# A change to a kernel

A Trainium2 kernel in raw Bass. Each change is traced through the code before it is run; then its result is given, and at the end why.

## The inputs

From the reference program:

~~~python
kernel_name = 'mk_lm_tower_d1_tok_ids256_r4_1c4cf9'
~~~

The reference program's inputs, by name, type and shape:

~~~text
x: int32 [8, 256]
L0_tok_byte_embed: float32 [64, 32]
L0_tok_channel_embed: float32 [4, 32]
L0_tok_start_token: float32 [32]
L0_tok_in_w: float32 [64, 32]
L0_tok_in_b: float32 [64]
L0_tok_conv_w: float32 [6, 64, 64, 3]
L0_tok_conv_b: float32 [6, 64]
L0_tok_pw_w: float32 [6, 64, 64]
L0_tok_pw_b: float32 [6, 64]
L0_tok_out1_w: float32 [64, 64]
L0_tok_out1_b: float32 [64]
L0_tok_out2_w: float32 [64, 64]
L0_tok_out2_b: float32 [64]
L0_attn_Q: float32 [8, 64, 64]
L0_attn_E: float32 [8, 64, 64]
L0_ffn_ln1_w: float32 [64]
L0_ffn_ln2_w: float32 [64]
L0_ffn_wq: float32 [64, 64]
L0_ffn_wk: float32 [32, 64]
L0_ffn_wv: float32 [32, 64]
L0_ffn_wo: float32 [64, 64]
L0_ffn_router_w: float32 [8, 64]
L0_ffn_w1: float32 [8, 170, 64]
L0_ffn_w2: float32 [8, 64, 170]
L0_ffn_w3: float32 [8, 170, 64]
~~~

## The kernel

This version passes the check below. Parts that the changes do not touch are left out, as marked.

~~~python
import concourse.bass as bass
from concourse import mybir
from contextlib import ExitStack
import numpy as np
B, T, C, V, EMB = 8, 256, 64, 64, 32
LAYERS, TAPS, PAD = 6, 3, 64
HEADS = 8
NH, NKV, HD = 4, 2, 16
NE, HID, MAIN = 8, 170, 128
REM = HID - MAIN
PAIRS, TILES, P = 4, 16, 128
CH = NE + NE // 2
NEG = -1e30
ATT_SCALE, FFN_SCALE, HH_SCALE = 64.0, 16.0, 4.0
def tower(nc, x, tcn_w, tcn_b, out2_b, emb, in_b, attn_q, attn_e, qkv_w, wo_t, ln1, ln2, router,
          w1m, w1r, w3m, w3r, w2m, w2r, cos_t, sin_t, out):
    f32, f16, bf16, i32 = mybir.dt.float32, mybir.dt.float16, mybir.dt.bfloat16, mybir.dt.int32
    ALU = mybir.AluOpType
    ACT = mybir.ActivationFunctionType
    AX = mybir.AxisListType.X
    NBLK = 3 * LAYERS + LAYERS + 2
    ctx = ExitStack()
    with ctx:
        def sb(name, shape, dt=f32):
            return ctx.enter_context(nc.sbuf_tensor(name, shape, dt))
        def sem(name):
            return ctx.enter_context(nc.semaphore(name))
        bank = [ctx.enter_context(nc.psum_tensor(f"bank{i}", [P, 512], f32)) for i in range(8)]
        NW, NX = NBLK * P, 4 * (PAD + T)
# ... lines 30 to 54 left out
        L = sb("L", [P, TILES, V])
# ... lines 56 to 60 left out
        s2 = sb("s2", [P, 2, 4, 2, V])
        shl = sb("shl", [P, 2, 4, 4, V], f16)
# ... lines 63 to 65 left out
        sTs = sb("sTs", [P, TILES, P], f16)
# ... lines 67 to 71 left out
        RING = 6
# ... lines 73 to 84 left out
        NWO = NH * C + NH
# ... lines 86 to 118 left out
        ge = sqr[:, 0, :, :].rearrange("p a (i j) -> p a i j", j=NE)
        gt = sqr[:, 1, :, :].rearrange("p a (i j) -> p a i j", j=NE)
        lowidx = sb("lowidx", [P, NE, NE])
        gate = sb("gate", [P, TILES, NE])
        sil = qT[:, :, 3, :]
        moe = qst[:, :, :, :, :, :].rearrange("p a b c d e -> p (a b c d e)")[:, 0:4 * 2 * NE * C].bitcast(f32) \
            .rearrange("p (a e c) -> p a e c", a=4, e=NE)
        fin = L
        names = ["ld_tok", "ld_emb", "ld_tcn0", "ld_tcn1", "ld_attn", "ld_ffn", "ld_w1", "ld_w3", "ld_w2", "stored",
                 "gchain", "consts", "memz", "bd_zero", "vchain", "embc_ready", "table_ps", "table_ready",
                 "onehot_ready", "emb_ps", "x_ready", "conv_ps", "hid_ready", "out_gelu", "pw_ps", "pw_gelu", "out1_ps",
                 "logits_ps", "logits_read", "lsub_ready", "exp_ready", "lsum_ready", "ln_ready", "var_ready", "rstd_ready",
                 "s_ready", "shl_ready", "h_ready", "tr32_ps", "tr16_ps", "sTs_ready", "twice_ready", "bdT_ready", "bdS_ready",
                 "M_ps", "M_ready", "q_ps", "q_ready", "om_ps", "om_ready", "o_ps", "o_ready", "o_high", "o_low", "e_ps", "h2_ready",
                 "var2_ready", "rstd2_ready", "q1_ready", "rinv_ready", "hr_ready", "hsplit_ready", "trh_ps", "hTs_ready",
                 "qkv_ps", "rope_ready", "parts2_ready", "v_ready", "split_ready", "stk_ps", "stk_ready", "p1_ps", "max_ready",
                 "nms_ready", "nmT_ps", "nmT_ready", "p2_ps", "exp2_ready", "y_ps", "y_ready", "yT_ps", "yT_ready",
                 "wo_ps", "x2_ready", "ym_ready", "ss_ready", "r2_ready", "fs_ready", "fsplit_ready", "trf_ps", "fTs_ready",
                 "rt_ps", "rexp_in", "rexp_ready", "gate_ready", "a_ps", "b_ps", "sil_ready", "hh_ready", "w2_ps",
                 "mix_ready", "fin_ready", "wts_ready", "w1cast", "w2_scaled", "w2_cast", "hx_ready", "hi_ready", "lo_ready", "wt_zero_low", "wt_zero_high"]
        S = {n: sem(n) for n in names}
        QKV_BANK = (5, 5, 2, 0)
        STACK_B = {(0, 0): 6, (0, 1): 7, (2, 1): 8, (2, 2): 9, (3, 0): 10, (3, 1): 11, (4, 1): 12, (4, 2): 13,
                   (5, 0): 14, (5, 1): 15}
        GATE_STEPS = ((6, 7, 8), (12, 13, 14), (36, 37, 38), (39, 46, 47))
        def stack_bank(g):
            return g % 2 if g < 6 else 1
        block = ctx.enter_context(nc.Block())
        def xrows(half):
            return x[4 * half:4 * half + 4, 0:T - 1]
# ... lines 149 to 202 left out
        def _(pool):
            n = [0]
            def link(ins):
                n[0] += 1
                ins.then_inc(S["gchain"], 1)
                pool.wait_ge(S["gchain"], n[0])
            made = [0]
            def const(ins):
                made[0] += 1
                ins.then_inc(S["consts"], 1)
                pool.wait_ge(S["consts"], made[0])
# ... lines 214 to 255 left out
            def split(dst, src, ready):
                link(nc.gpsimd.tensor_copy(dst[:, :, 0, :], src))
                nc.gpsimd.tensor_tensor(dst[:, :, 1, :], src, dst[:, :, 0, :], ALU.subtract).then_inc(S[ready], 1)
            def inverse_root(dst, src, p, before, ready):
                g4 = slice(4 * p, 4 * p + 4)
                pool.wait_ge(S[before], p + 1)
                nc.gpsimd.tensor_tensor(stat[:, dst, g4], stat[:, src, g4], neghalf[:, 0:4], ALU.pow) \
                    .then_inc(S[ready], 1)
            def variance_root(p):
                inverse_root(4, 3, p, "var_ready", "rstd_ready")
            def first_split(p):
                pool.wait_ge(S["s_ready"], p + 1)
                if p >= 2:
                    pool.wait_ge(S["M_ps"], p - 1)
                split(shl[:, p % 2, :, 1:3, :], s2[:, p % 2, :, 0, :], "shl_ready")
            def first_h(p):
                g4 = slice(4 * p, 4 * p + 4)
                pool.wait_ge(S["ln_ready"], 1)
                nc.gpsimd.tensor_tensor(h[:, g4, :], L[:, g4, :], stat[:, 1, g4].unsqueeze(2)
                                        .to_broadcast([P, 4, V]), ALU.subtract).then_inc(S["h_ready"], 1)
            def variance2_root(p):
                inverse_root(12, 11, p, "var2_ready", "rstd2_ready")
            def square2_root(p):
                inverse_root(6, 5, p, "q1_ready", "rinv_ready")
            def second_split(p):
                pool.wait_ge(S["hr_ready"], p + 1)
                if p:
                    pool.wait_ge(S["trh_ps"], p)
                split(shlB[:, :, :, :], hrB[:, :, :], "hsplit_ready")
            def third_root(p):
                inverse_root(8, 7, p, "ss_ready", "r2_ready")
            def third_split(p):
                pool.wait_ge(S["fs_ready"], p + 1)
                if p >= 2:
                    pool.wait_ge(S["trf_ps"], p - 1)
                split(shl[:, p % 2, :, 1:3, :], s2[:, p % 2, :, 0, :], "fsplit_ready")
            def head_sum(b):
                pool.wait_ge(S["ym_ready"], 2 * b + 2)
                m = ym[:, b % 2, :, :, :]
                link(nc.gpsimd.tensor_tensor(m[:, :, 0:2, :], m[:, :, 0:2, :], m[:, :, 2:4, :], ALU.add))
                link(nc.gpsimd.tensor_tensor(m[:, :, 0, :], m[:, :, 0, :], m[:, :, 1, :], ALU.add))
                nc.gpsimd.tensor_tensor(x2[:, 2 * b:2 * b + 2, :], m[:, :, 0, :], xf[:, 2 * b:2 * b + 2, :],
                                        ALU.add).then_inc(S["x2_ready"], 1)
                pool.wait_ge(S["x2_ready"], b + 1)
            def both_rows(p):
                g4 = slice(4 * p, 4 * p + 4)
                nc.gpsimd.tensor_tensor(hx[:, g4, :], h[:, g4, :], x2[:, g4, :], ALU.add).then_inc(S["hx_ready"], 1)
                pool.wait_ge(S["hx_ready"], p + 1)
            def low_part(u):
                v, i = u // 3, u % 3
                pool.wait_ge(S["hi_ready"], u + 1)
                if v >= 3:
                    pool.wait_ge(S["w2_ps"], 4 * (v - 2))
                nc.gpsimd.tensor_tensor(hhx[:, v % 3, 1, i, :], hh[:, u % RING, :], hhx[:, v % 3, 0, i, :],
                                        ALU.subtract).then_inc(S["lo_ready"], 1)
                pool.wait_ge(S["lo_ready"], u + 1)
            pool.wait_ge(S["w2_scaled"], 2)
            for i, (dst, src) in enumerate(((w2h, w2s), (w2xh, w2x))):
                link(nc.gpsimd.tensor_copy(dst[:, 0, :, :], src))
                nc.gpsimd.tensor_tensor(dst[:, 1, :, :], src, dst[:, 0, :, :], ALU.subtract).then_inc(S["w2_cast"], 1)
                pool.wait_ge(S["w2_cast"], i + 1)
            variance_root(0)
            first_split(0)
            variance_root(1)
            def pair_parts(p):
                pool.wait_ge(S["rope_ready"], 1)
                pool.wait_ge(S["stk_ps"], 4 * (p - 1))
                r6 = rope[:, :, :].rearrange("p a (n e) -> p a n e", e=HD)
                t6 = rot[:, :, :].rearrange("p a (n e) -> p a n e", e=HD)
                d_ = qst[:, p % 2, :, :, :, :]
                q_, k_ = slice(0, 4), slice(4, 6)
                link(nc.gpsimd.tensor_copy(d_[:, :, :, 0, :], r6))
                link(nc.gpsimd.tensor_tensor(t6, r6, d_[:, :, :, 0, :], ALU.subtract))
                link(nc.gpsimd.tensor_copy(d_[:, :, q_, 3, :], t6[:, :, q_, :]))
                link(nc.gpsimd.tensor_copy(d_[:, :, k_, 1, :], t6[:, :, k_, :]))
                link(nc.gpsimd.tensor_tensor(d_[:, :, q_, 5, :], t6[:, :, q_, :], d_[:, :, q_, 3, :], ALU.subtract))
                link(nc.gpsimd.tensor_tensor(d_[:, :, k_, 2, :], t6[:, :, k_, :], d_[:, :, k_, 1, :], ALU.subtract))
                for i, (heads, dst, src) in enumerate(((q_, 1, 0), (q_, 2, 0), (q_, 4, 3), (k_, 3, 0), (k_, 5, 0),
                                                       (k_, 4, 1))):
                    nc.gpsimd.tensor_copy(d_[:, :, heads, dst, :], d_[:, :, heads, src, :]) \
                        .then_inc(S["parts2_ready"], 1)
                    pool.wait_ge(S["parts2_ready"], i + 1)
            def low_rows(g):
                pool.wait_ge(S["o_high"], g + 1)
                nc.gpsimd.tensor_tensor(oTx[:, g % 2, 1, :, :], oT[:, g % 2, :, :], oTx[:, g % 2, 0, :, :],
                                        ALU.subtract).then_inc(S["o_low"], 1)
                pool.wait_ge(S["o_low"], g + 1)
            for g in range(TILES):
# ... lines 344 to 346 left out
                if s == 0 and p + 1 < PAIRS:
                    first_split(p + 1)
                if g == 4:
                    first_h(0)
# ... lines 351 to 383 left out
        def _(act):
            def conv_gelu(l, p):
                act.wait_ge(S["conv_ps"], PAIRS * l + p + 1)
                if l:
                    act.wait_ge(S["pw_ps"], PAIRS * (l - 1) + p + 1)
                nc.scalar.activation(hid1[:, p, :], bank[p][:, 0:T], ACT.Gelu,
                                     bias=bt[:, l:l + 1]).then_inc(S["hid_ready"], 1)
            def pw_gelu(l, p):
                act.wait_ge(S["pw_ps"], PAIRS * l + p + 1)
                if l:
                    act.wait_ge(S["x_ready"], PAIRS * l + p + 1)
                nc.scalar.activation(hid2[:, p, :], bank[4 + p][:, 0:T], ACT.Gelu,
                                     bias=bt[:, LAYERS + l:LAYERS + l + 1]).then_inc(S["pw_gelu"], 1)
            def out_gelu(p):
                act.wait_ge(S["out1_ps"], p + 1)
                nc.scalar.activation(hid1[:, p, :], bank[p][:, 0:T], ACT.Gelu,
                                     bias=bt[:, 2 * LAYERS:2 * LAYERS + 1]).then_inc(S["out_gelu"], 1)
            act.wait_ge(S["ld_tcn0"], 64)
            for l in range(LAYERS - 1):
# ... lines 403 to 419 left out
            def exponentials(p):
                act.wait_ge(S["lsub_ready"], p + 1)
                if p >= 2:
                    act.wait_ge(S["lsum_ready"], p - 1)
                nc.scalar.activation(ex[:, p % 2, :, :], L[:, 4 * p:4 * p + 4, :], ACT.Exp) \
                    .then_inc(S["exp_ready"], 1)
            def chunk_rows(p):
                act.wait_ge(S["s_ready"], p + 1)
                act.wait_ge(S["consts"], 9)
                for src in range(2):
                    for dst in range(2):
                        sq = slice(64 * src, 64 * src + 64)
                        dq = slice(64 * dst, 64 * dst + 64)
                        o = bdS[dq, 8 * p:8 * p + 8, dq].rearrange("p (a cc) i -> p a cc i", cc=2)[:, :, src, :]
                        r = nc.scalar.copy(o, s2[sq, p % 2, :, dst, :])
                r.then_inc(S["bdS_ready"], 1)
            def rows_twice(p):
                act.wait_ge(S["shl_ready"], p + 1)
                nc.scalar.copy(shl[:, p % 2, :, 0:4:3, :], shl[:, p % 2, :, 1:3, :]) \
                    .then_inc(S["twice_ready"], 1)
            def turned_rows(p):
                act.wait_ge(S["tr32_ps"], p + 1)
                for hf in range(2):
                    q = slice(64 * hf, 64 * hf + 64)
                    r = nc.scalar.copy(bdT[q, 8 * p:8 * p + 8, q], bank[0][q, :].rearrange("p (a u) -> p a u", u=64))
                r.then_inc(S["bdT_ready"], 1)
                act.wait_ge(S["tr16_ps"], p + 1)
                nc.scalar.copy(sTs[:, 4 * p:4 * p + 4, :].rearrange("p a b -> p (a b)"),
                               bank[1][:, 0:256].bitcast(f16)).then_inc(S["sTs_ready"], 1)
            def outer_out(p):
                act.wait_ge(S["M_ps"], p + 1)
                for hf in range(2):
                    q = slice(64 * hf, 64 * hf + 64)
                    r = nc.scalar.copy(bdM[q, 2 * p:2 * p + 2, :, q],
                                       bank[1][q, 0:384].rearrange("p (b k j) -> p b k j", b=2, k=3))
                r.then_inc(S["M_ready"], 1)
            def q_out(p, a):
                act.wait_ge(S["q_ps"], 4 * p + a + 1)
                if p >= 2:
                    act.wait_ge(S["o_ps"], 4 * (p - 1))
                nc.scalar.mul(qT[:, p % 2, a, :], bank[2 + a % 2][:, :], 1.0 / ATT_SCALE).then_inc(S["q_ready"], 1)
            def o_out(g):
                act.wait_ge(S["o_ps"], g + 1)
                if g >= 2:
                    act.wait_ge(S["o_low"], g - 1)
                nc.scalar.mul(oT[:, g % 2, :, :].rearrange("p a (cc t) -> p cc a t", cc=2),
                              bank[6][:, :].rearrange("p (cc a t) -> p cc a t", cc=2, a=4), 1.0 / ATT_SCALE) \
                    .then_inc(S["o_ready"], 1)
                act.wait_ge(S["o_ready"], g + 1)
                if g >= 2:
                    act.wait_ge(S["e_ps"], g - 1)
                nc.scalar.copy(oTx[:, g % 2, 0, :, :], oT[:, g % 2, :, :]).then_inc(S["o_high"], 1)
            def h_rows(p):
                act.wait_ge(S["trh_ps"], p + 1)
                nc.scalar.copy(hTs[:, 4 * p:4 * p + 4, :].rearrange("p a b -> p (a b)"),
                               bank[QKV_BANK[p]][:, 0:256].bitcast(f16)).then_inc(S["hTs_ready"], 1)
            def stacked(g):
                act.wait_ge(S["stk_ps"], g + 1)
                nc.scalar.copy(qkT[:, g, :, :].rearrange("p a b -> p (a b)"),
                               bank[stack_bank(g)][0:96, 0:384].bitcast(bf16)).then_inc(S["stk_ready"], 1)
            chunk_rows(0)
            turned_rows(0)
            rows_twice(0)
            outer_out(0)
            for a in range(4):
                q_out(0, a)
            exponentials(0)
            exponentials(1)
            for g in range(TILES):
                p, s = g // 4, g % 4
                if s == 3 and p + 1 < PAIRS:
                    q_out(p + 1, 3)
                o_out(g)
                if g == 2:
                    exponentials(2)
                    exponentials(3)
                if g == 3:
                    act.wait_ge(S["lsum_ready"], PAIRS)
                    nc.scalar.activation(stat[:, 1, :], stat[:, 0, :], ACT.Ln).then_inc(S["ln_ready"], 1)
                if s == 0 and p + 1 < PAIRS:
                    chunk_rows(p + 1)
                if s == 0 and p >= 2:
                    h_rows(p - 2)
                if s == 1 and p + 1 < PAIRS:
                    rows_twice(p + 1)
                    turned_rows(p + 1)
                if s == 2 and p + 1 < PAIRS:
                    outer_out(p + 1)
                    for a in range(3):
                        q_out(p + 1, a)
                if p == PAIRS - 1:
                    stacked(s)
            def probs(b, u):
                act.wait_ge(S["p2_ps"], 3 * b + u + 1)
                if b >= 2:
                    act.wait_ge(S["y_ps"], b - 1)
                nc.scalar.activation(pT[:, b % 2, u, :], bank[5 + (3 * b + u) % 2][:, :],
                                     ACT.Exp).then_inc(S["exp2_ready"], 1)
            def y_rows(b):
                act.wait_ge(S["y_ps"], b + 1)
                if b >= 2:
                    act.wait_ge(S["wo_ps"], 2 * b - 2)
                nc.scalar.copy(yT[:, b % 2, :], bank[7][:, 0:T]).then_inc(S["yT_ready"], 1)
            def f_rows(p, b_):
                act.wait_ge(S["trf_ps"], p + 1)
                nc.scalar.copy(fTs[:, 4 * p:4 * p + 4, :].rearrange("p a b -> p (a b)"),
                               bank[b_][:, 0:256].bitcast(f16)).then_inc(S["fTs_ready"], 1)
            def router_exp(p):
                act.wait_ge(S["rexp_in"], p + 1)
                nc.scalar.activation(lg[:, p, :, :], lg[:, p, :, :], ACT.Exp).then_inc(S["rexp_ready"], 1)
# ... lines 530 to 550 left out
            def high_part(u):
                v, i = u // 3, u % 3
                act.wait_ge(S["hh_ready"], u + 1)
                if v >= 3:
                    act.wait_ge(S["w2_ps"], 4 * (v - 2))
                nc.scalar.copy(hhx[:, v % 3, 0, i, :], hh[:, u % RING, :]).then_inc(S["hi_ready"], 1)
# ... lines 557 to 576 left out
        def _(dve):
            n = [0]
            def link(ins):
                n[0] += 1
                ins.then_inc(S["vchain"], 1)
                dve.wait_ge(S["vchain"], n[0])
            V_ = nc.vector
# ... lines 584 to 604 left out
            for p in range(PAIRS):
                dve.wait_ge(S["emb_ps"], p + 1)
                V_.tensor_copy(Xp[:, p, PAD + 1:PAD + T], bank[p][:, 1:T]).then_inc(S["x_ready"], 1)
            def residual(l, p):
                dve.wait_ge(S["pw_gelu"], PAIRS * l + p + 1)
                dve.wait_ge(S["conv_ps"], PAIRS * l + p + 1)
                V_.tensor_tensor(Xp[:, p, PAD:PAD + T], Xp[:, p, PAD:PAD + T], hid2[:, p, :], ALU.add) \
                    .then_inc(S["x_ready"], 1)
            def split16(hi, lo, src, scale, scratch):
                link(V_.tensor_scalar(scratch, src, scale, None, ALU.mult))
                link(V_.tensor_copy(hi, scratch))
                link(V_.tensor_tensor(lo, scratch, hi, ALU.subtract))
            def weights_setup(stage):
# ... lines 618 to 631 left out
                elif stage in (2, 3):
                    dve.wait_ge(S["ld_w1" if stage == 2 else "ld_w3"], 64)
                    dst = w1h if stage == 2 else w3h
                    link(V_.tensor_scalar(w1s[:, :, :], w1s[:, :, :], lns[:, 1:2], FFN_SCALE, ALU.mult, ALU.mult))
# ... lines 636 to 647 left out
            def bc4(ap):
                return ap.unsqueeze(2).to_broadcast([P, 4, V])
            def logits_out(p):
                g4 = slice(4 * p, 4 * p + 4)
                dve.wait_ge(S["logits_ps"], p + 1)
                (V_.tensor_tensor(L[:, g4, :].rearrange("p (hf tt) v -> p tt hf v", hf=2),
                                      bank[4 + p][:, 0:256].rearrange("p (tt hf v) -> p tt hf v", tt=2, hf=2),
                                      b2bc[:, :].unsqueeze(1).unsqueeze(1).to_broadcast([P, 2, 2, V]), ALU.add)
                 .then_inc(S["logits_read"], 1))
            def ln0_a(p):
                g4 = slice(4 * p, 4 * p + 4)
                dve.wait_ge(S["logits_read"], p + 1)
                link(V_.tensor_reduce(stat[:, 2, g4], L[:, g4, :], AX, ALU.max))
                V_.tensor_tensor(L[:, g4, :], L[:, g4, :], bc4(stat[:, 2, g4]), ALU.subtract) \
                    .then_inc(S["lsub_ready"], 1)
                dve.wait_ge(S["lsub_ready"], p + 1)
            def centre(p, src, c_, q_, at, ready):
                g4 = slice(4 * p, 4 * p + 4)
                link(V_.tensor_reduce(stat[:, 2, g4], src, AX, ALU.add))
                link(V_.scalar_tensor_tensor(c_, bc4(stat[:, 2, g4]), -1.0 / V, src, ALU.mult, ALU.add))
                link(V_.tensor_tensor(q_, c_, c_, ALU.mult))
                link(V_.tensor_reduce(stat[:, 9, g4], q_, AX, ALU.add))
                V_.tensor_scalar(stat[:, at, g4], stat[:, 9, g4], 1.0 / V, 1e-5, ALU.mult, ALU.add) \
                    .then_inc(S[ready], 1)
            def ln0_b(p):
                centre(p, L[:, 4 * p:4 * p + 4, :], cen[:, p % 2], sqr[:, p % 2], 3, "var_ready")
            def exp_sum(p):
                dve.wait_ge(S["exp_ready"], p + 1)
                V_.tensor_reduce(stat[:, 0, 4 * p:4 * p + 4], ex[:, p % 2, :, :], AX, ALU.add) \
                    .then_inc(S["lsum_ready"], 1)
            def ln0_c(p):
                g4 = slice(4 * p, 4 * p + 4)
                dve.wait_ge(S["rstd_ready"], p + 1)
                if p >= 2:
                    dve.wait_ge(S["shl_ready"], p - 1)
                    dve.wait_ge(S["M_ps"], p - 1)
                    dve.wait_ge(S["bdS_ready"], p - 1)
                V_.tensor_tensor(s2[:, p % 2, :, :, :], cen[:, p % 2, :, :].unsqueeze(2).to_broadcast([P, 4, 2, V]),
                                 stat[:, 4, g4].unsqueeze(2).unsqueeze(2).to_broadcast([P, 4, 2, V]), ALU.mult) \
                    .then_inc(S["s_ready"], 1)
            def mask_omega(g):
                dve.wait_ge(S["om_ps"], g + 1)
                if g >= 2:
                    dve.wait_ge(S["o_ps"], g - 1)
                V_.tensor_tensor(om[:, g % 2, :].rearrange("p (a t) -> p a t", t=64),
                                 bank[4][:, :].rearrange("p (a t) -> p a t", t=64),
                                 trimul[:, :].unsqueeze(1).to_broadcast([P, 8, 64]), ALU.mult) \
                    .then_inc(S["om_ready"], 1)
            def ln2_a(p):
                g4 = slice(4 * p, 4 * p + 4)
                dve.wait_ge(S["e_ps"], 4 * p + 4)
                dve.wait_ge(S["h_ready"], p + 1)
                V_.tensor_tensor(h[:, g4, :], h[:, g4, :], bank[7][:, 0:256].rearrange("p (a c) -> p a c", a=4),
                                 ALU.add).then_inc(S["h2_ready"], 1)
                dve.wait_ge(S["h2_ready"], p + 1)
            def ln2_b(p):
                if p:
                    dve.wait_ge(S["hr_ready"], p)
                centre(p, h[:, 4 * p:4 * p + 4, :], cenB[:, :, :], sqrB[:, :, :], 11, "var2_ready")
            def ln2_c(p):
                g4 = slice(4 * p, 4 * p + 4)
                dve.wait_ge(S["rstd2_ready"], p + 1)
                link(V_.tensor_tensor(xf[:, g4, :], cenB[:, :, :], bc4(stat[:, 12, g4]), ALU.mult))
                link(V_.tensor_tensor(stat[:, 10, g4], stat[:, 12, g4], stat[:, 12, g4], ALU.mult))
                link(V_.tensor_tensor(stat[:, 10, g4], stat[:, 10, g4], stat[:, 9, g4], ALU.mult))
                V_.tensor_scalar(stat[:, 5, g4], stat[:, 10, g4], 1.0 / V, 1e-6, ALU.mult, ALU.add) \
                    .then_inc(S["q1_ready"], 1)
            def ln2_d(p):
                g4 = slice(4 * p, 4 * p + 4)
                dve.wait_ge(S["rinv_ready"], p + 1)
                if p:
                    dve.wait_ge(S["hsplit_ready"], p)
                V_.tensor_tensor(hrB[:, :, :], xf[:, g4, :], bc4(stat[:, 6, g4]), ALU.mult) \
                    .then_inc(S["hr_ready"], 1)
# ... lines 722 to 729 left out
                    def half(ap, k):
                        return ap.rearrange("p a (n two e) -> p a n two e", two=2, e=8)[:, :, :, k, :]
# ... lines 732 to 741 left out
            def exact_parts(p):
                if p >= 2:
                    dve.wait_ge(S["stk_ps"], 4 * (p - 1))
                r6 = rope[:, :, :].rearrange("p a (n e) -> p a n e", e=HD)
                t6 = rot[:, :, :].rearrange("p a (n e) -> p a n e", e=HD)
                d_ = qst[:, p % 2, :, :, :, :]
                link(V_.tensor_copy(d_[:, :, :, 0, :], r6))
                link(V_.tensor_tensor(t6, r6, d_[:, :, :, 0, :], ALU.subtract))
                link(V_.tensor_copy(d_[:, :, 0:4, 3, :], t6[:, :, 0:4, :]))
                link(V_.tensor_copy(d_[:, :, 4:6, 1, :], t6[:, :, 4:6, :]))
            def exact_parts_end(p):
                t6 = rot[:, :, :].rearrange("p a (n e) -> p a n e", e=HD)
                d_ = qst[:, p % 2, :, :, :, :]
                V_.tensor_tensor(d_[:, :, 0:4, 5, :], t6[:, :, 0:4, :], d_[:, :, 0:4, 3, :], ALU.subtract)
                V_.tensor_tensor(d_[:, :, 4:6, 2, :], t6[:, :, 4:6, :], d_[:, :, 4:6, 1, :], ALU.subtract)
                V_.tensor_copy(d_[:, :, 0:4, 1, :], d_[:, :, 0:4, 0, :])
                V_.tensor_copy(d_[:, :, 0:4, 2, :], d_[:, :, 0:4, 0, :])
                V_.tensor_copy(d_[:, :, 0:4, 4, :], d_[:, :, 0:4, 3, :])
                V_.tensor_copy(d_[:, :, 4:6, 3, :], d_[:, :, 4:6, 0, :])
                V_.tensor_copy(d_[:, :, 4:6, 5, :], d_[:, :, 4:6, 0, :])
                n_split = min(p, 2) + 1
                V_.tensor_copy(d_[:, :, 4:6, 4, :], d_[:, :, 4:6, 1, :]).then_inc(S["split_ready"], 1)
                dve.wait_ge(S["split_ready"], n_split)
            dve.wait_ge(S["ld_tcn1"], 48)
            residual(LAYERS - 1, 0)
            residual(LAYERS - 1, 1)
            residual(LAYERS - 1, 2)
            logits_out(0)
            ln0_a(0)
            residual(LAYERS - 1, 3)
            ln0_b(0)
            logits_out(1)
            ln0_c(0)
            logits_out(2)
            logits_out(3)
            ln0_a(1)
            ln0_b(1)
            ln0_a(2)
            ln0_a(3)
            dve.wait_ge(S["consts"], 6)
            for g in range(TILES):
                p, s = g // 4, g % 4
                mask_omega(g)
                if g == 0:
                    exp_sum(0)
                    exp_sum(1)
# ... lines 788 to 808 left out
            def row_max(b):
                for u in range(3):
                    dve.wait_ge(S["p1_ps"], 3 * b + u + 1)
                    g, h0, nh = (2 * b, 0, 4) if u == 0 else (2 * b + 1, 2 * (u - 1), 2)
                    V_.tensor_reduce(nmx[:, g, h0:h0 + nh],
                                     bank[3 + (3 * b + u) % 2][:, :].rearrange("p (n s) -> p n s", n=nh),
                                     AX, ALU.max, negate=True).then_inc(S["max_ready"], 1)
                dve.wait_ge(S["max_ready"], 3 * b + 3)
                src, d_, r_ = nmx[:, 2 * b:2 * b + 2, :], nms[:, b % 2, :, :, :], nmr[:, b % 2, :, :]
# ... lines 818 to 821 left out
                link(V_.tensor_copy(d_[:, :, :, 1], r_))
                V_.tensor_tensor(d_[:, :, :, 2], r_, d_[:, :, :, 1], ALU.subtract).then_inc(S["nms_ready"], 1)
            def max_out(b):
                dve.wait_ge(S["nmT_ps"], b + 1)
                if b >= 2:
                    dve.wait_ge(S["p2_ps"], 3 * b - 3)
                V_.tensor_copy(nmT[:, b % 2, :, :].rearrange("p a b -> p (a b)"),
                               bank[0][0:3 * NH, 0:P].bitcast(bf16)).then_inc(S["nmT_ready"], 1)
            def share(g):
                b = g // 2
                dve.wait_ge(S["wo_ps"], g + 1)
                if b >= 2:
                    dve.wait_ge(S["x2_ready"], b - 1)
                link(V_.reciprocal(rec[:, g, :], bank[2][:, NH * C:NWO]))
                V_.tensor_tensor(ym[:, b % 2, g % 2, :, :], bank[2][:, 0:NH * C].rearrange("p (n c) -> p n c", n=NH),
                                 rec[:, g, :].unsqueeze(2).to_broadcast([P, NH, C]), ALU.mult) \
                    .then_inc(S["ym_ready"], 1)
            def rms_square(p):
                g4 = slice(4 * p, 4 * p + 4)
                dve.wait_ge(S["x2_ready"], 2 * p + 2)
                link(V_.tensor_tensor(sqr[:, p % 2, :, :], x2[:, g4, :], x2[:, g4, :], ALU.mult))
                link(V_.tensor_reduce(stat[:, 10, g4], sqr[:, p % 2, :, :], AX, ALU.add))
                V_.tensor_scalar(stat[:, 7, g4], stat[:, 10, g4], 1.0 / C, 1e-6, ALU.mult, ALU.add) \
                    .then_inc(S["ss_ready"], 1)
            def rms_rows(p):
                g4 = slice(4 * p, 4 * p + 4)
                dve.wait_ge(S["r2_ready"], p + 1)
                if p >= 2:
                    dve.wait_ge(S["fsplit_ready"], p - 1)
                V_.tensor_tensor(s2[:, p % 2, :, 0, :], x2[:, g4, :], bc4(stat[:, 8, g4]), ALU.mult) \
                    .then_inc(S["fs_ready"], 1)
            def b8(ap):
                return ap.unsqueeze(2).to_broadcast([P, 4, NE])
            def router_in(p):
                g4 = slice(4 * p, 4 * p + 4)
                dve.wait_ge(S["rt_ps"], p + 1)
                l_ = lg[:, p, :, :]
                ps = bank[(1, 1, 7, 4)[p]][:, 0:4 * NE].rearrange("p (a e) -> p a e", a=4)
                link(V_.tensor_reduce(stat[:, 10, g4], ps, AX, ALU.max))
                link(V_.tensor_tensor(l_, ps, b8(stat[:, 10, g4]), ALU.subtract))
                V_.tensor_scalar(l_, l_, 1.0 / FFN_SCALE, None, ALU.mult).then_inc(S["rexp_in"], 1)
            def ranks(p):
                dve.wait_ge(S["rexp_ready"], p + 1)
                l_ = lg[:, p, :, :]
                e_i = l_.unsqueeze(3).to_broadcast([P, 4, NE, NE])
                e_j = l_.unsqueeze(2).to_broadcast([P, 4, NE, NE])
                low = lowidx[:, :, :].unsqueeze(1).to_broadcast([P, 4, NE, NE])
                link(V_.tensor_tensor(gt[:, :, :, :], e_j, e_i, ALU.is_gt))
                link(V_.tensor_tensor(ge[:, :, :, :], e_j, e_i, ALU.is_ge))
                link(V_.tensor_tensor(ge[:, :, :, :], ge[:, :, :, :], low, ALU.mult))
            def ranks_end(p):
                g4 = slice(4 * p, 4 * p + 4)
                link(V_.tensor_tensor(ge[:, :, :, :], ge[:, :, :, :], gt[:, :, :, :], ALU.max))
                link(V_.tensor_reduce(gate[:, g4, :], ge[:, :, :, :], AX, ALU.add))
            def gates(p):
                g4 = slice(4 * p, 4 * p + 4)
                l_ = lg[:, p, :, :]
                link(V_.scalar_tensor_tensor(gate[:, g4, :], gate[:, g4, :], 1.5, l_, ALU.is_lt, ALU.mult))
                link(V_.tensor_reduce(stat[:, 10, g4], l_, AX, ALU.add))
                link(V_.tensor_reduce(stat[:, 9, g4], gate[:, g4, :], AX, ALU.add))
                link(V_.scalar_tensor_tensor(stat[:, 9, g4], stat[:, 10, g4], 1e-9, stat[:, 9, g4], ALU.mult, ALU.add))
                link(V_.reciprocal(stat[:, 10, g4], stat[:, 9, g4]))
                V_.scalar_tensor_tensor(gate[:, g4, :], gate[:, g4, :], 1.0 / (HH_SCALE * FFN_SCALE),
                                        b8(stat[:, 10, g4]), ALU.mult, ALU.mult) \
                    .then_inc(S["gate_ready"], 1)
                dve.wait_ge(S["gate_ready"], p + 1)
# ... lines 888 to 919 left out
            def mix(g):
                dve.wait_ge(S["w2_ps"], 16 * (g // 4) + 12 + g % 4 + 1)
                V_.tensor_tensor(moe[:, g % 4, :, :], bank[4 + g % 4][:, :].rearrange("p (e c) -> p e c", e=NE),
                                 gate[:, g, :].unsqueeze(2).to_broadcast([P, NE, C]), ALU.mult) \
                    .then_inc(S["mix_ready"], 1)
            def reduce_rows(g):
                dve.wait_ge(S["mix_ready"], g + 1)
                dve.wait_ge(S["hx_ready"], PAIRS)
                link(V_.tensor_reduce(fin[:, g, :], moe[:, g % 4, :, :].rearrange("p e c -> p c e"), AX, ALU.add))
                V_.tensor_tensor(fin[:, g, :], fin[:, g, :], hx[:, g, :], ALU.add).then_inc(S["fin_ready"], 1)
# ... lines 930 to 962 left out
        def _(pe):
            def mm(out_, l_, r_, a, z, skip=False):
                return nc.tensor.matmul(out_, l_, r_, start=a, stop=z, skip_group_check=skip)
# ... lines 966 to 973 left out
            def conv(l, p):
                pe.wait_ge(S["x_ready"], PAIRS * l + p + 1)
                if l:
                    pe.wait_ge(S["hid_ready"], PAIRS * (l - 1) + p + 1)
                for k in range(TAPS):
                    at = PAD - (TAPS - 1 - k) * 2 ** l
                    r = mm(bank[p][:, 0:T], Wt[:, (TAPS + 1) * l + k, :], Xp[:, p, at:at + T], k == 0, k == TAPS - 1)
                r.then_inc(S["conv_ps"], 1)
            def pointwise(l, p):
                pe.wait_ge(S["hid_ready"], PAIRS * l + p + 1)
                if l:
                    pe.wait_ge(S["pw_gelu"], PAIRS * (l - 1) + p + 1)
                mm(bank[4 + p][:, 0:T], Wt[:, (TAPS + 1) * l + TAPS, :], hid1[:, p, :], True, True) \
                    .then_inc(S["pw_ps"], 1)
            def out1(p):
                pe.wait_ge(S["x_ready"], PAIRS * LAYERS + p + 1)
                mm(bank[p][:, 0:T], Wt[:, NBLK - 2, :], Xp[:, p, PAD:PAD + T], True, True) \
                    .then_inc(S["out1_ps"], 1)
            def logits(p):
                pe.wait_ge(S["out_gelu"], p + 1)
                for tt in range(2):
                    r = mm(bank[4 + p][:, P * tt:P * tt + P], hid1[:, p, P * tt:P * tt + P], Wt[:, NBLK - 1, :],
                           True, True)
                r.then_inc(S["logits_ps"], 1)
            for l in range(LAYERS - 1):
# ... lines 999 to 1006 left out
                for p in range(PAIRS):
                    pointwise(l, p)
            l = LAYERS - 1
            conv(l, 0)
            conv(l, 1)
# ... lines 1012 to 1025 left out
            def prep(p):
                pe.wait_ge(S["s_ready"], p + 1)
                pe.wait_ge(S["consts"], 3)
                if p == 0:
                    pe.wait_ge(S["out_gelu"], 2)
                else:
                    pe.wait_ge(S["bdT_ready"], p)
                    pe.wait_ge(S["M_ready"], p)
                for a in range(4):
                    r = nc.tensor.transpose(bank[0][:, P * a:P * a + P],
                                            s2[:, p % 2, a, :, :].rearrange("p a b -> p (a b)"), identf[:, :])
                r.then_inc(S["tr32_ps"], 1)
                pe.wait_ge(S["shl_ready"], p + 1)
                for a in range(4):
                    r = nc.tensor.transpose(bank[1][:, 64 * a:64 * a + 64].bitcast(f16),
                                            shl[:, p % 2, a, 1:3, :].rearrange("p a b -> p (a b)"), ident16[:, :])
                r.then_inc(S["tr16_ps"], 1)
            def outer_sums(p):
                pe.wait_ge(S["sTs_ready"], p + 1)
                pe.wait_ge(S["twice_ready"], p + 1)
                for hf in range(2):
                    for k in range(3):
                        o = bank[1][:, 64 * (3 * hf + k):64 * (3 * hf + k) + 64]
                        parts = [(2 * hf, 64 if k == 0 else P)] + ([(2 * hf + 1, 64)] if k == 2 else [])
                        prods = [(a, rows, x_, w_) for a, rows in parts for x_, w_ in ((0, 0), (0, 1), (1, 0))]
                        for i, (a, rows, x_, w_) in enumerate(prods):
                            r = mm(o, shl[0:rows, p % 2, a, 2 * x_:2 * x_ + 2, :].rearrange("p a b -> p (a b)"),
                                   shl[0:rows, p % 2, a, 1 + w_, :], i == 0, i == len(prods) - 1)
                r.then_inc(S["M_ps"], 1)
            def query(p, a):
                if p == 0 and a == 0:
                    pe.wait_ge(S["wts_ready"], 1)
                    pe.wait_ge(S["out_gelu"], PAIRS)
                if 4 * p + a >= 2:
                    pe.wait_ge(S["q_ready"], 4 * p + a - 1)
                rhs = sTs[:, 4 * p:4 * p + 4, :].rearrange("p a b -> p (a b)")
                for w in range(2):
                    r = mm(bank[2 + a % 2][:, :], qwh[:, w, a, :], rhs, w == 0, w == 1)
                r.then_inc(S["q_ps"], 1)
            def omega(g):
                p = g // 4
                pe.wait_ge(S["q_ready"], 4 * p + 4)
                pe.wait_ge(S["bdT_ready"], p + 1)
                if g == 0:
                    pe.wait_ge(S["logits_read"], 1)
                if g >= 1:
                    pe.wait_ge(S["om_ready"], g)
                for cc in range(2):
                    t0 = P * (g % 4) + 64 * cc
                    r = mm(bank[4][:, 256 * cc:256 * cc + 256].rearrange("p (a t) -> p a t", a=4),
                           bdT[:, 2 * g + cc, :], qT[:, p % 2, :, t0:t0 + 64], True, True)
                r.then_inc(S["om_ps"], 1)
            def attend(g):
                p = g // 4
                pe.wait_ge(S["om_ready"], g + 1)
                pe.wait_ge(S["bdS_ready"], p + 1)
                pe.wait_ge(S["M_ready"], p + 1)
                if g == 0:
                    pe.wait_ge(S["logits_read"], 3)
                if g >= 1:
                    pe.wait_ge(S["o_ready"], g)
                for cc in range(2):
                    k = 2 * (g % 2) + cc
                    o = bank[6][:, 256 * cc:256 * cc + 256]
                    t0 = P * (g % 4) + 64 * cc
                    r = mm(o, bdS[:, 2 * g + cc, :], om[:, g % 2, 256 * cc:256 * cc + 256], True, k == 0)
                    if k:
                        r = mm(o.rearrange("p (a t) -> p a t", a=4), bdM[:, g // 2, k - 1, :],
                               qT[:, p % 2, :, t0:t0 + 64], False, True)
                r.then_inc(S["o_ps"], 1)
            def project(g):
                pe.wait_ge(S["o_low"], g + 1)
                if g == 0:
                    pe.wait_ge(S["logits_read"], 4)
                if g % 4 == 0 and g:
                    pe.wait_ge(S["h2_ready"], g // 4)
                for a in range(4):
                    for n, (x_, w_) in enumerate(((0, 0), (0, 1), (1, 0))):
                        r = mm(bank[7][:, 64 * (g % 4):64 * (g % 4) + 64], oTx[:, g % 2, x_, a, :], ewx[:, w_, a, :],
                               a == 0 and n == 0, a == 3 and n == 2)
                r.then_inc(S["e_ps"], 1)
            def rows(p):
                pe.wait_ge(S["hsplit_ready"], p + 1)
                before = (("logits_read", 2), ("v_ready", 1), ("q_ready", TILES), ("nmT_ready", 4))[p]
                pe.wait_ge(S[before[0]], before[1])
                b_ = bank[QKV_BANK[p]]
                for a in range(4):
                    r = nc.tensor.transpose(b_[:, 64 * a:64 * a + 64].bitcast(f16),
                                            shlB[:, a, :, :].rearrange("p a b -> p (a b)"), ident16[:, :])
                r.then_inc(S["trh_ps"], 1)
            def qkv(p):
                pe.wait_ge(S["hTs_ready"], p + 1)
                if p == 0:
                    pe.wait_ge(S["w1cast"], 1)
                for a in range(4):
                    for w in range(2):
                        r = mm(bank[QKV_BANK[p]][:, P * a:P * a + P], hTs[:, 4 * p + a, :], qkvh[:, w, :], w == 0, w == 1)
                r.then_inc(S["qkv_ps"], 1)
            def stack(g):
# ... lines 1125 to 1129 left out
                if g < 2:
                    pe.wait_ge(S[("bdT_ready", "M_ready")[g]], PAIRS)
                else:
                    pe.wait_ge(S["stk_ready"], g - 1 if g < 6 else g)
                for n_ in range(6):
                    r = nc.tensor.transpose(bank[stack_bank(g)][0:96, 64 * n_:64 * n_ + 64].bitcast(bf16),
# ... lines 1136 to 1138 left out
            def scores_for_max(b, u):
                pe.wait_ge(S["stk_ready"], 2 * b + (1 if u == 0 else 2))
                U = 3 * b + u
                if U == 0:
# ... lines 1143 to 1161 left out
            def max_rows(b):
                pe.wait_ge(S["nms_ready"], b + 1)
                if b:
                    pe.wait_ge(S["nmT_ready"], b)
                if b == 0:
                    pe.wait_ge(S["stk_ready"], 5)
                if b == 4:
                    pe.wait_ge(S["v_ready"], PAIRS)
                for a in range(2):
                    r = nc.tensor.transpose(bank[0][0:3 * NH, 64 * a:64 * a + 64].bitcast(bf16),
                                            nms[:, b % 2, a, :, :].rearrange("p a b -> p (a b)"), identb[:, :])
                r.then_inc(S["nmT_ps"], 1)
            def scores_shifted(b, u):
                pe.wait_ge(S["nmT_ready"], b + 1)
                U = 3 * b + u
# ... lines 1177 to 1212 left out
            def out_rows(b, a):
                pe.wait_ge(S["yT_ready"], b + 1)
                g = 2 * b + a
                if g:
                    pe.wait_ge(S["ym_ready"], g)
                else:
                    pe.wait_ge(S["v_ready"], 3)
                    pe.wait_ge(S["ld_ffn"], 16 * 16)
                mm(bank[2][:, 0:NWO], yT[:, b % 2, P * a:P * a + P], wo_sb[:, :], True, True) \
                    .then_inc(S["wo_ps"], 1)
            def f_transposed(p, b_):
# ... lines 1224 to 1228 left out
                elif p == 2:
                    pe.wait_ge(S["exp2_ready"], 3 * B)
                else:
                    pe.wait_ge(S["mix_ready"], 1)
                for a in range(4):
                    r = nc.tensor.transpose(bank[b_][:, 64 * a:64 * a + 64].bitcast(f16),
                                            shl[:, p % 2, a, 1:3, :].rearrange("p a b -> p (a b)"), ident16[:, :])
                r.then_inc(S["trf_ps"], 1)
            def routed(p, b_):
                pe.wait_ge(S["fTs_ready"], p + 1)
                if p == 2:
                    pe.wait_ge(S["yT_ready"], B)
                if p == 3:
                    pe.wait_ge(S["mix_ready"], 5)
                for a in range(4):
                    for w in range(2):
                        r = mm(bank[b_][:, NE * a:NE * a + NE], fTs[:, 4 * p + a, :], rwh[:, w, :], w == 0, w == 1)
                r.then_inc(S["rt_ps"], 1)
            prep(0)
            outer_sums(0)
            for a in range(4):
                query(0, a)
            omega(0)
            pe.wait_ge(S["ld_attn"], 48)
            for g in range(TILES):
                p, s = g // 4, g % 4
                if s == 0 and p >= 2:
                    rows(p - 2)
                if s == 3 and p + 1 < PAIRS:
                    query(p + 1, 3)
                    attend(g)
                    omega(g + 1)
                else:
                    if g + 1 < TILES:
                        omega(g + 1)
                    attend(g)
                if s == 2 and p + 1 < PAIRS:
                    outer_sums(p + 1)
                    query(p + 1, 0)
                if g:
                    project(g - 1)
                if s == 1 and p + 1 < PAIRS:
                    prep(p + 1)
                if s == 2 and p + 1 < PAIRS:
                    query(p + 1, 1)
                    query(p + 1, 2)
                if s == 1 and p >= 2:
                    qkv(p - 2)
                if p == PAIRS - 1:
                    stack(s)
            scores_for_max(0, 0)
# ... lines 1280 to 1286 left out
            def stack_at(b, place):
                if (b, place) in STACK_B:
                    stack(STACK_B[b, place])
# ... lines 1290 to 1322 left out
            def down(n_, k, t_):
# ... lines 1324 to 1327 left out
                if v == 0 and t_ >= 2:
                    pe.wait_ge(S["fTs_ready"] if t_ == 2 else S["rexp_in"], 3)
                if n_ and k == 0:
                    pe.wait_ge(S["mix_ready"], 4 * (n_ - 1) + t_ + 1)
                if t_ == 0 and n_ in (1, 2) and k == 0:
                    pe.wait_ge(S["fTs_ready"] if n_ == 1 else S["rexp_in"], PAIRS)
                o = bank[4 + t_]
                c = slice(P * t_, P * t_ + P)
# ... lines 1336 to 1344 left out
            for n_ in range(PAIRS):
                rhs = fTs[:, 4 * n_:4 * n_ + 4, :].rearrange("p a b -> p (a b)")
                pe.wait_ge(S["fTs_ready"], n_ + 1)
                for k in range(NE // 2):
                    for i in range(3):
# ... lines 1350 to 1352 left out
                        for w_, b0, read, done in ((w1h, 0, "sil_ready", "a_ps"), (w3h, 2, "hh_ready", "b_ps")):
                            if u == 0:
                                pe.wait_ge(S["nmT_ready" if b0 == 0 else "ym_ready"], B if b0 == 0 else TILES)
                                pe.wait_ge(S["w1cast"], 2)
                            if u == 1:
                                pe.wait_ge(S["rexp_in" if b0 == 0 else "max_ready"], 2 if b0 == 0 else 3 * B)
                            if u >= 2:
                                pe.wait_ge(S[read], u - 1)
# ... lines 1361 to 1377 left out
def kernel(**inputs):
# ... lines 1379 to 1384 left out
    def cat(*xs):
        return _np.concatenate(xs, axis=1)
# ... lines 1387 to 1397 left out
    cos_t = (_np.tile(_np.cos(ang), (1, NH + NKV)) * scale).astype(_np.float32)
    sin_t = (_np.tile(_np.sin(ang) * sign, (1, NH + NKV)) * scale).astype(_np.float32)
# ... lines 1400 to 1414 left out
    for name, v in arrs.items():
        v = _np.ascontiguousarray(v)
        arrays[f"in_{name}_dram"] = v
        args.append(nc.dram_tensor(f"in_{name}_dram", v.shape, _mybir.dt.from_np(v.dtype), kind="ExternalInput").ap())
    args.append(nc.dram_tensor("out_0_dram", (B, T, C), _mybir.dt.float32, kind="ExternalOutput").ap())
# ... lines 1420 to 1423 left out
~~~

## The check

Each version is built for the chip and then run in the instruction-level simulator with its race detector on. The run must end, and the outputs must be finite and agree with the reference within bounds. A version can fail by a data race, a semaphore race, a deadlock, NaN or inf, wrong values, a read of memory that it has not written, or a refusal by the build. The simulator fills memory that was never written with NaN and refuses most reads of bytes that still belong to an earlier tile.

## Change 1, to the kernel above

~~~diff
--- before.py
+++ after.py
@@ -128,7 +128,7 @@
                  "gchain", "consts", "memz", "bd_zero", "vchain", "embc_ready", "table_ps", "table_ready",
                  "onehot_ready", "emb_ps", "x_ready", "conv_ps", "hid_ready", "out_gelu", "pw_ps", "pw_gelu", "out1_ps",
                  "logits_ps", "logits_read", "lsub_ready", "exp_ready", "lsum_ready", "ln_ready", "var_ready", "rstd_ready",
-                 "s_ready", "shl_ready", "h_ready", "tr32_ps", "tr16_ps", "sTs_ready", "twice_ready", "bdT_ready", "bdS_ready",
+                 "s_ready", "shl0_ready", "shl_ready", "h_ready", "tr32_ps", "tr16_ps", "sTs_ready", "twice_ready", "bdT_ready", "bdS_ready",
                  "M_ps", "M_ready", "q_ps", "q_ready", "om_ps", "om_ready", "o_ps", "o_ready", "o_high", "o_low", "e_ps", "h2_ready",
                  "var2_ready", "rstd2_ready", "q1_ready", "rinv_ready", "hr_ready", "hsplit_ready", "trh_ps", "hTs_ready",
                  "qkv_ps", "rope_ready", "parts2_ready", "v_ready", "split_ready", "stk_ps", "stk_ready", "p1_ps", "max_ready",
@@ -315,7 +315,6 @@
                 nc.gpsimd.tensor_tensor(dst[:, 1, :, :], src, dst[:, 0, :, :], ALU.subtract).then_inc(S["w2_cast"], 1)
                 pool.wait_ge(S["w2_cast"], i + 1)
             variance_root(0)
-            first_split(0)
             variance_root(1)
             def pair_parts(p):
                 pool.wait_ge(S["rope_ready"], 1)
@@ -434,7 +433,7 @@
                         r = nc.scalar.copy(o, s2[sq, p % 2, :, dst, :])
                 r.then_inc(S["bdS_ready"], 1)
             def rows_twice(p):
-                act.wait_ge(S["shl_ready"], p + 1)
+                act.wait_ge(S["shl_ready" if p else "shl0_ready"], max(p, 1))
                 nc.scalar.copy(shl[:, p % 2, :, 0:4:3, :], shl[:, p % 2, :, 1:3, :]) \
                     .then_inc(S["twice_ready"], 1)
             def turned_rows(p):
@@ -480,9 +479,11 @@
             chunk_rows(0)
             turned_rows(0)
             rows_twice(0)
+            q_out(0, 0)
+            q_out(0, 1)
             outer_out(0)
-            for a in range(4):
-                q_out(0, a)
+            q_out(0, 2)
+            q_out(0, 3)
             exponentials(0)
             exponentials(1)
             for g in range(TILES):
@@ -504,8 +505,9 @@
                     rows_twice(p + 1)
                     turned_rows(p + 1)
                 if s == 2 and p + 1 < PAIRS:
+                    q_out(p + 1, 0)
                     outer_out(p + 1)
-                    for a in range(3):
+                    for a in range(1, 3):
                         q_out(p + 1, a)
                 if p == PAIRS - 1:
                     stacked(s)
@@ -679,7 +681,7 @@
                 g4 = slice(4 * p, 4 * p + 4)
                 dve.wait_ge(S["rstd_ready"], p + 1)
                 if p >= 2:
-                    dve.wait_ge(S["shl_ready"], p - 1)
+                    dve.wait_ge(S["shl_ready"], max(p - 2, 1))
                     dve.wait_ge(S["M_ps"], p - 1)
                     dve.wait_ge(S["bdS_ready"], p - 1)
                 V_.tensor_tensor(s2[:, p % 2, :, :, :], cen[:, p % 2, :, :].unsqueeze(2).to_broadcast([P, 4, 2, V]),
@@ -767,11 +769,16 @@
             residual(LAYERS - 1, 1)
             residual(LAYERS - 1, 2)
             logits_out(0)
+            dve.wait_ge(S["logits_read"], 1)
+            ln0_b(0)
+            residual(LAYERS - 1, 3)
             ln0_a(0)
-            residual(LAYERS - 1, 3)
-            ln0_b(0)
             logits_out(1)
             ln0_c(0)
+            dve.wait_ge(S["s_ready"], 1)
+            link(V_.tensor_copy(shl[:, 0, :, 1, :], s2[:, 0, :, 0, :]))
+            V_.tensor_tensor(shl[:, 0, :, 2, :], s2[:, 0, :, 0, :], shl[:, 0, :, 1, :], ALU.subtract) \
+                .then_inc(S["shl0_ready"], 1)
             logits_out(2)
             logits_out(3)
             ln0_a(1)
@@ -1035,7 +1042,7 @@
                     r = nc.tensor.transpose(bank[0][:, P * a:P * a + P],
                                             s2[:, p % 2, a, :, :].rearrange("p a b -> p (a b)"), identf[:, :])
                 r.then_inc(S["tr32_ps"], 1)
-                pe.wait_ge(S["shl_ready"], p + 1)
+                pe.wait_ge(S["shl_ready" if p else "shl0_ready"], max(p, 1))
                 for a in range(4):
                     r = nc.tensor.transpose(bank[1][:, 64 * a:64 * a + 64].bitcast(f16),
                                             shl[:, p % 2, a, 1:3, :].rearrange("p a b -> p (a b)"), ident16[:, :])
@@ -1053,6 +1060,7 @@
                                    shl[0:rows, p % 2, a, 1 + w_, :], i == 0, i == len(prods) - 1)
                 r.then_inc(S["M_ps"], 1)
             def query(p, a):
+                pe.wait_ge(S["sTs_ready"], p + 1)
                 if p == 0 and a == 0:
                     pe.wait_ge(S["wts_ready"], 1)
                     pe.wait_ge(S["out_gelu"], PAIRS)
@@ -1245,9 +1253,11 @@
                         r = mm(bank[b_][:, NE * a:NE * a + NE], fTs[:, 4 * p + a, :], rwh[:, w, :], w == 0, w == 1)
                 r.then_inc(S["rt_ps"], 1)
             prep(0)
+            query(0, 0)
+            query(0, 1)
             outer_sums(0)
-            for a in range(4):
-                query(0, a)
+            query(0, 2)
+            query(0, 3)
             omega(0)
             pe.wait_ge(S["ld_attn"], 48)
             for g in range(TILES):
@@ -1263,8 +1273,8 @@
                         omega(g + 1)
                     attend(g)
                 if s == 2 and p + 1 < PAIRS:
+                    query(p + 1, 0)
                     outer_sums(p + 1)
-                    query(p + 1, 0)
                 if g:
                     project(g - 1)
                 if s == 1 and p + 1 < PAIRS:
~~~

### Trace

1. The hunks, in order.
 - The names list gains `shl0_ready`.
 - Pool loses `first_split(0)` (`shl[:,0,:,1:3]`, one `shl_ready` increment).
 - ACT `rows_twice(p)` waits `shl0_ready` ≥ 1 for p = 0 and `shl_ready` ≥ p otherwise.
 - The ACT prologue puts `q_out(0,0)` and `q_out(0,1)` before `outer_out(0)`. In the loop `q_out(p+1,0)` goes before `outer_out(p+1)`. Banks 1, 2, 3; `q_ready`, `M_ready`.
 - DVE `ln0_c` waits `shl_ready` ≥ max(p-2,1) for p ≥ 2.
 - The DVE prologue runs `ln0_b(0)` before `residual(5,3)` and `ln0_a(0)`, and splits `s2[:,0,:,0]` into `shl[:,0,:,1]` and `shl[:,0,:,2]`.
 - PE `prep` changes its wait like `rows_twice`; `query` gains `sTs_ready` ≥ p+1.
 - The PE prologue and loop move queries ahead of `outer_sums`.

2. The `shl_ready` count. It is incremented by `first_split` only, now for p = 1, 2, 3, so split p gives value p. `prep(1)` waits 1, `prep(2)` 2, `prep(3)` 3; `rows_twice` the same. For p = 0 both wait on `shl0_ready` ≥ 1, which one DVE instruction raises once. Each semaphore has one incrementing engine. No wait can be met by the wrong split.

3. The new DVE split. `ln0_c(0)` writes `s2[:,0]` and increments `s_ready`; `dve.wait_ge(S["s_ready"], 1)` follows, so the read of `s2` is ordered. The `tensor_copy` is in `link`, which waits on `vchain`, so the subtract reads a finished `shl[:,0,:,1,:]`. The Trainium skill's VectorE page warns that DRAIN does not make a same-engine read after write safe; both dependencies here have a semaphore wait. Shapes are [P,4,V] on every operand, all in SBUF starting at partition 0, fp32 in and f16 out, matching what Pool's `split(shl[:, p % 2, :, 1:3, :], ...)` wrote at positions 1 and 2. The second half has no wait on DVE after it, but its readers wait for `shl0_ready`, and that increment follows the linked copy.

4. Can a later writer of `shl[:,0]` meet it? `first_split(2)` waits `M_ps` ≥ 1. `outer_sums(0)` follows `prep(0)`, which waited `shl0_ready`, and also waits `twice_ready` ≥ 1. DVE's writes, ACT's doubling and PE's reads therefore all precede Pool's rewrite. The `first_split(1)` path writes `shl[:,1]`, a different half.

5. Rewriting `s2`. `ln0_c(2)` overwrites `s2[:,0]`. Its old readers are the DVE split, PE's transposes and ACT's `chunk_rows(0)`. The DVE split is ordered through `shl0_ready`, then `prep(0)`, then `M_ps` ≥ 1; PE through the same value; ACT through `bdS_ready` ≥ 1. `ln0_c(3)` overwrites `s2[:,1]`, read by Pool's split 1: `max(1,1)` = 1 is exactly split 1. Closed on both slots.

6. Is the p = 2 wait, now on split 1 instead of split 0, a cycle? Split 1 needs `s_ready` ≥ 2, from `ln0_c(1)`. Pool reaches `first_split(1)` at g = 0, after a few unprinted lines (344 to 346). The placement of `ln0_c(1)` and `ln0_c(2)` lies in unprinted lines 788 to 808. The sequence 1 then 2 is forced by the count semantics of `s_ready`, since waits for p+1 assume it. Split 1 itself has no `M_ps` wait (`p >= 2` only). Even if Pool first handled `low_rows(0)`, that needs `attend(0)`, whose DVE input `mask_omega(0)` is the first call of DVE's loop. The printed lines give no cycle.

7. Reordered `ln0_b(0)`. It reads raw `L` after `dve.wait_ge(S["logits_read"], 1)`. Does the missing max subtraction alter values? `centre` subtracts the mean, and a per-row constant cancels; only fp32 rounding differs. Scratch `stat[:,2,g4]` gets the sum first, is read by the linked `scalar_tensor_tensor`, then `ln0_a(0)` writes the max. The in-place write of `L` follows reads that were linked. The unlinked last operation touches `stat[:,9]` and `stat[:,3]` only. Pool's `variance_root(0)` may overlap `ln0_a(0)`, but it touches `stat[:,3]` and `stat[:,4]`, while `ln0_a` touches `stat[:,2]`. ACT's `exponentials(0)` still waits `lsub_ready` ≥ 1.

8. `ln0_b(0)` now writes `cen[:,0]` and `sqr[:,0]` before `residual(5,3)`. Their declarations are among the left-out lines, so an alias to TCN data cannot be excluded by print. Nothing printed shows one. `residual(5,3)` itself needs no result from PE's later queries, so no new circular wait arises: `ln0_b(0)` has only `vchain` waits.

9. Prologue of PE against ACT. PE: `prep(0)`, query 0, query 1, `outer_sums(0)`, query 2, query 3. ACT: `chunk_rows`, `turned_rows`, `rows_twice`, q_out 0, q_out 1, `outer_out(0)`, q_out 2, q_out 3.
 - Query 0 waits `sTs_ready` ≥ 1 from `turned_rows(0)`, which needs only `tr32_ps` and `tr16_ps`; also `wts_ready` and `out_gelu` ≥ 4.
 - Before, `outer_sums(0)` supplied the `sTs_ready` wait for the query; the added line in `query` replaces it.
 - q_out 0 and 1 need `q_ps` 1 and 2, both issued before `outer_sums(0)`; `outer_sums(0)` needs `twice_ready` 1, given before q_out 0. Query 2 needs `q_ready` ≥ 1, query 3 needs ≥ 2, both already passed on ACT. No circle.

10. Could `wts_ready` depend on `M_ps` or `M_ready`, now that it gates `outer_sums(0)`? Its increment is in unprinted lines (`weights_setup` is partly left out). On DVE, `mask_omega(0)` needs `om_ps`, hence `q_ready` ≥ 4, hence `wts_ready`, so a DVE producer stands before the loop, where the printed calls contain no `M_ps` wait for p = 0 or 1. `out_gelu` ≥ 4 needs `residual(5,3)`, which DVE reaches before any wait on these queries. No printed line makes a circle.

11. Loop, s = 2, taking p = 0 (g = 2). PE: `omega(3)`, `attend(2)`, `query(1,0)`, `outer_sums(1)`, `project(1)`, queries (1,1), (1,2). `query(1,0)` waits `sTs_ready` ≥ 2, from ACT's g = 1 `turned_rows(1)`, and `q_ready` ≥ 3, already 4. It writes bank 2, emptied by q_out(0,2), the third increment. ACT at g = 2: `o_out(2)` needs `o_ps` 3, from `attend(2)` before the query; then q_out(1,0), `outer_out(1)`. Query (1,2) waits `q_ready` ≥ 5, given by q_out(1,0). Last trip p = 2 (g = 10): `query(3,0)` waits `q_ready` ≥ 11; q_out(3,0) waits `o_ps` ≥ 8, long past, so `qT[:,1]` is free of pair 1. Bank 1 is handled as before: `outer_sums` waits `sTs_ready`, and `prep(p)` waits `M_ready` ≥ p.

12. Removing `first_split(0)` from Pool also removes its `s_ready` ≥ 1 wait. Pool's next printed actions wait `var_ready` ≥ 2 and `s_ready` ≥ 2, each stronger. The `link` counter `n` runs by call, so fewer calls keep it consistent. One more semaphore stays within the 256 on the core, of which some are reserved.

13. Weighing. No certain fault is found. The riskiest new access is DVE's write of `shl[:,0,:,1:3]` and its read of `s2[:,0]`; these are closed by `pe.wait_ge(S["shl_ready" if p else "shl0_ready"], max(p, 1))` together with the `M_ps` waits in `first_split` and `ln0_c`. What remains is the unprinted storage of `cen` and `sqr` and the producer of `wts_ready`. The forecast is a pass.

Verdict before the run: it passes the check (chance of passing: 85 in 100).

### Result

The version passed the check.

## Why change 1 passed

A near version read memory that it had not written, or went out of bounds:

~~~text
RuntimeError: Attempt to read data for sbuf tensor sTs (id: 37) accessed memory that's uninitialized
~~~

From that version to this one:

~~~diff
--- before.py
+++ after.py
@@ -1061,4 +1061,5 @@
                 r.then_inc(S["M_ps"], 1)
             def query(p, a):
+                pe.wait_ge(S["sTs_ready"], p + 1)
                 if p == 0 and a == 0:
                     pe.wait_ge(S["wts_ready"], 1)
~~~

The riskiest move is a query placed ahead of `outer_sums`. `query(p, a)` reads `sTs[:, 4 * p:4 * p + 4, :]`, which ACT writes in `turned_rows(p)` with `.then_inc(S["sTs_ready"], 1)`. In the old order `outer_sums(p)` came first on PE, and its `pe.wait_ge(S["sTs_ready"], p + 1)` covered the later queries. For the moved queries (a = 0 or 1) the other waits in `query` do not: `wts_ready` and `out_gelu` concern weights and banks, and `q_ready` ≥ 4p+a-1, where it stands, counts only copies of the pair before.

The near version lacks only `pe.wait_ge(S["sTs_ready"], p + 1)` in `query`, and it stopped with a read of uninitialized `sTs`. Each pair has its own four slots, so an early query for any pair meets unwritten bytes. The message does not name the query; `query(0, 0)`, the first moved one, is likely.

The added wait cannot hang on the printed lines. `turned_rows(p)` needs only `tr32_ps` and `tr16_ps`, raised in `prep(p)`, which PE issues before the query in both places. ACT moved `q_out(0, 0)`, `q_out(0, 1)` and `q_out(p + 1, 0)` to match. The deciding rule comes from the code's semaphores; the message shows what their absence costs in the simulator.

On a chip. No chip run of this version is shown, and a pass in the simulator leaves that open.

The trace in hindsight. The forecast was right. Step 9 decided it: it saw that "`outer_sums(0)` supplied the `sTs_ready` wait for the query" and that the added line replaces it; step 11 repeated this for `query(1,0)` with `sTs_ready` ≥ 2. Recounted, the waits agree: `q_ready` 1, 2, 3, 5 and 11, `o_ps` 8. Step 13 ranked the DVE split of `shl` as riskiest, while the near run shows the moved query was a real place to break. Steps 6, 8 and 10 leaned on left-out lines; in the simulator the pass settles their doubts about `ln0_c` placement, `cen` and `sqr` storage and the `wts_ready` producer.

To carry over. When an instruction moves ahead of a neighbour on the same engine, list the waits that the neighbour performed for it and check that each one now stands in the moved code, and that its producer does not need the moved instruction.
